# A change to a kernel

A Trainium2 kernel in Tile. Each change is traced through the code before it is run; then its result is given, and at the end why.

## The inputs

From the reference program:

~~~python
kernel_name = 'mk_cond_seq_d4_seqx_r4_36b2bd'
~~~

The reference program's inputs, by name, type and shape:

~~~text
x: float32 [64, 64, 256]
cond_256: float32 [64, 64]
L0_cond_norm_w: float32 [256, 64]
L0_cond_up_w: float32 [2048, 256]
L0_cond_down_w: float32 [256, 1024]
L1_cond_attn_gamma_w: float32 [256, 64]
L1_cond_attn_beta_w: float32 [256, 64]
L1_cond_W_q: float32 [256, 256]
L1_cond_W_k: float32 [256, 256]
L1_cond_W_v: float32 [256, 256]
L1_cond_W_o: float32 [256, 256]
L1_cond_attn_alpha_w: float32 [256, 64]
L1_cond_ffn_gamma_w: float32 [256, 64]
L1_cond_ffn_beta_w: float32 [256, 64]
L1_cond_gate_w: float32 [1024, 256]
L1_cond_hidden_w: float32 [1024, 256]
L1_cond_out_w: float32 [256, 1024]
L1_cond_out_b: float32 [256]
L1_cond_ffn_alpha_w: float32 [256, 64]
L2_cond_weight: float32 [256]
L2_cond_bias: float32 [256]
L2_cond_lin_w: float32 [256, 64]
L2_cond_lin_b: float32 [256]
L3_cond_Wd: float32 [128, 256]
L3_cond_bd: float32 [128]
L3_cond_Wu: float32 [256, 128]
L3_cond_bu: float32 [256]
L3_cond_Wdd: float32 [32768, 64]
L3_cond_bdd: float32 [32768]
L3_cond_Wdu: float32 [32768, 64]
L3_cond_bdu: float32 [32768]
~~~

## The kernel

This version passes the check below. Parts that the changes do not touch are left out, as marked.

~~~python
from contextlib import ExitStack
import concourse.bass as bass
import concourse.tile as tile
from concourse import mybir
from concourse.masks import make_identity
from concourse._compat import with_exitstack
F32 = mybir.dt.float32
F32R = mybir.dt.float32r
BF16 = mybir.dt.bfloat16
AF = mybir.ActivationFunctionType
ALU = mybir.AluOpType
AX = mybir.AxisListType
PSUM = bass.MemoryType.PSUM
DRAM = bass.MemoryType.DRAM
P = 128
NB = 64
L = 64
D = 256
NTOK = NB * L
T = 512
NBLK = NTOK // T
BB = T // L
TT = T // P
FF = 1024
BN = 128
X1 = 5
MAGIC = 12582912.0
V_NORM, V_AG, V_AB, V_AA, V_FG, V_FB, V_FA, V_LIN = range(8)
@with_exitstack
def tile_kernel(ctx: ExitStack, tc, xT, x, condT, cw, upT, downT, qkvT, woT, ghT, outT_w,
                vecs, rows, g1, g2, gb, out):
    nc = tc.nc
    const = ctx.enter_context(tc.tile_pool(name="const", bufs=1))
    wts = ctx.enter_context(tc.tile_pool(name="wts", bufs=1))
    main = ctx.enter_context(tc.tile_pool(name="main", bufs=1))
    dram = ctx.enter_context(tc.tile_pool(name="dram", bufs=1, space=DRAM))
    x1d = dram.tile([NTOK, D], F32, name="x1d")
    x2d = dram.tile([NTOK, D], F32, name="x2d")
    alphad = dram.tile([3, NB, D], F32, name="alphad")
    s1d = dram.tile([2, NB, 128, BN], F32, name="s1d")
    s2d = dram.tile([2, NB, 64, D], F32, name="s2d")
    pools = {}
    side = ExitStack()
    pools["kv"] = side.enter_context(tc.tile_pool(name="kv", bufs=1, side="right"))
    phase = ExitStack()
    pools["a"] = phase.enter_context(tc.tile_pool(name="a", bufs=1))
    pools["ps"] = phase.enter_context(tc.tile_pool(name="psa", bufs=1, space=PSUM))
    pools["tags"] = dict(mm=8)
    uid = [0]
    def bank(tag):
        uid[0] += 1
        tags = pools["tags"]
        if tag not in tags:
            tag = "mm"
        return pools["ps"].tile([P, 512], F32, tag=tag, bufs=tags[tag], name=f"{tag}_{uid[0]}")
    def banks(tag, n):
        uid[0] += 1
        return pools["ps"].tile([P, n, 512], F32, tag=tag, bufs=pools["tags"][tag], name=f"{tag}_{uid[0]}")
    def block(name):
        return main.tile([P, TT, D], F32, tag="x1", bufs=X1, name=name)
    def tok(ap, i):
        return ap[i * T:(i + 1) * T, :].rearrange("(t p) d -> p t d", p=P)
    def mm3(out, l, r, first, last):
        nc.tensor.matmul(out, lhsT=l[0], rhs=r[0], start=first, stop=False)
        nc.tensor.matmul(out, lhsT=l[0], rhs=r[1], start=False, stop=False)
        nc.tensor.matmul(out, lhsT=l[1], rhs=r[0], start=False, stop=last)
    def b3(ap):
        return ap.rearrange("p (b l) -> p b l", l=L)
    ordered = ExitStack()
    ordered.enter_context(tc.manual_schedule(engines={mybir.EngineType.PE, mybir.EngineType.Activation, mybir.EngineType.DVE, mybir.EngineType.Pool}))
    ident = const.tile([P, P], F32, name="ident")
    make_identity(nc, ident)
    nhalf = const.tile([P, TT], F32, name="nhalf")
    nc.gpsimd.memset(nhalf, -0.5)
    ct = const.tile([P, NB], F32, name="ct")
    cwn = main.tile([64, D], F32, tag="st", bufs=2, name="cwn")
    nc.sync.dma_start(out=ct[0:64], in_=condT)
    nc.scalar.dma_start(out=cwn, in_=cw[:, V_NORM, :])
    gl = pools["a"].tile([P, NB], F32, name="gl")
    cv = const.tile([P, 8, 2, NB], F32, name="cv")
    vc = const.tile([P, 7, 2], F32, name="vc")
    w2 = const.tile([P, 2], F32, name="w2")
    par = const.tile([P, 2], F32, name="par")
    def bc(v, c, i, bs=slice(0, BB)):
        n = bs.stop - bs.start
        return cv[:, v, c, i * BB + bs.start:i * BB + bs.stop].unsqueeze(2).broadcast_to([P, n, L])
    def cond_vector(cwv, pb, o=0):
        for c in range(2):
            nc.tensor.matmul(pb[:, o + c * NB:o + (c + 1) * NB], lhsT=cwv[:, c * P:(c + 1) * P], rhs=ct[0:64],
                             start=True, stop=True)
        return pb[:, o:o + 2 * NB].rearrange("p (c b) -> p c b", c=2)
    def cond_norm():
        nc.vector.tensor_scalar(cv[:, V_NORM], cond_vector(cwn, bank("mm")), 1.0, None, ALU.add)
    crest = {}
    def cond_load():
        nc.sync.dma_start(out=vc, in_=vecs)
        bo = crest["bo"] = main.tile([NB, D], F32, tag="xg", bufs=2, name="bo")
        nc.sync.dma_start(out=bo, in_=rows[0:1, :].broadcast_to([NB, D]))
        cwt = crest["w"] = main.tile([P, 4, D], F32, tag="x1", bufs=X1, name="cwt")
        nc.sync.dma_start(out=cwt[0:64], in_=cw[:, 1:5, :])
        nc.sync.dma_start(out=cwt[64:128, 0:3], in_=cw[:, 5:8, :])
    def cond_rest():
        part = const.tile([P, 1], mybir.dt.int32, name="part")
        nc.gpsimd.iota(part, pattern=[[0, 1]], base=0, channel_multiplier=1)
        pbit = const.tile([P, 1], mybir.dt.int32, name="pbit")
        nc.vector.tensor_scalar(pbit, part, 16, None, ALU.bitwise_and)
        pf = const.tile([P, 1], F32, name="pf")
        nc.vector.tensor_copy(pf, pbit)
        nc.vector.tensor_scalar(par[:, 1:2], pf, 1.0 / 16.0, None, ALU.mult)
        nc.vector.tensor_scalar(par[:, 0:1], pf, -1.0 / 16.0, 1.0, ALU.mult, ALU.add)
        nc.vector.tensor_tensor(w2, vc[:, 1, :], vc[:, 1, :], ALU.mult)
        bo = crest["bo"]
        al = main.tile([NB, 3, D], F32, tag="xn", bufs=1, name="al")
        pbs = [bank("mm") for _ in range(4)]
        cwt = crest["w"]
        for k in range(4):
            for c in range(2):
                for h in range(2 if k < 3 else 1):
                    hs = slice(64 * h, 64 * h + 64)
                    nc.tensor.matmul(pbs[h][:, (2 * k + c) * NB:(2 * k + c + 1) * NB],
                                     lhsT=cwt[hs, k, c * P:(c + 1) * P], rhs=ct[hs], start=True, stop=True)
        for h, k in ((0, V_AA - 1), (1, V_FA - 5)):
            hs = slice(64 * h, 64 * h + 64)
            nc.tensor.matmul(pbs[2 + h][:NB, :D], lhsT=ct[hs], rhs=cwt[hs, k], start=True, stop=True)
        src = [pb.rearrange("p (v c b) -> p v c b", c=2, b=NB) for pb in pbs[:2]]
        nc.vector.tensor_copy(cv[:, 1:5], src[0])
        nc.vector.tensor_copy(cv[:, 5:7], src[1][:, 0:2])
        for h in range(2):
            nc.vector.tensor_copy(al[:, h], pbs[2 + h][:NB, :D])
        th = main.tile([P, 2, NB], F32, tag="st", bufs=2, name="th")
        for c in range(2):
            nc.scalar.activation(th[:, c], src[1][:, 2, c], AF.Tanh, bias=vc[:, 3, c:c + 1])
        nc.vector.tensor_tensor(al[:, 2], al[:, 1], bo, ALU.mult)
        nc.gpsimd.dma_start(out=alphad.rearrange("v b d -> b v d"), in_=al)
        for c in range(2):
            nc.vector.tensor_scalar(th[:, c], th[:, c], vc[:, 2, c:c + 1], vc[:, 1, c:c + 1], ALU.add, ALU.mult)
            nc.vector.tensor_scalar(cv[:, V_LIN, c], th[:, c], vc[:, 2, c:c + 1], None, ALU.add)
    class Splitter:
        def __init__(self, eng, *jobs):
            self.eng = eng
            self.todo = [(hi, lo, src.rearrange("(c p) n -> p c n", p=P), c, slice(j, j + step))
                         for hi, lo, src, kc, n, step in jobs for c in range(kc) for j in range(0, n, step)]
            self.there = []
        def load(self):
            if self.todo:
                hi, lo, v, c, js = self.todo.pop(0)
                uid[0] += 1
                st = main.tile([P, 512], F32, tag="st", bufs=2, name=f"st{uid[0]}")[:, :js.stop - js.start]
                nc.sync.dma_start(out=st, in_=v[:, c, js])
                self.there.append((hi[:, c, js], lo[:, c, js], st))
        def turn(self):
            if self.there:
                hi, lo, st = self.there.pop(0)
                nc.scalar.copy(hi, st)
                self.eng.tensor_tensor(lo, st, hi.bitcast(F32), ALU.subtract)
            self.load()
    def two(pool, name, kc, n):
        return [pool.tile([P, kc, n], F32R, name=f"{name}{k}") for k in range(2)]
    qkv = two(wts, "qkv", 2, 3 * D)
    wo = two(wts, "wo", 2, D)
    def rsqrt(ss, scale, eps, name, n=TT):
        ms = main.tile([P, TT], F32, tag="ms", bufs=2, name=f"ms_{name}")
        nc.gpsimd.tensor_scalar(ms[:, :n], ss, scale, eps, ALU.mult, ALU.add)
        rs = main.tile([P, TT], F32, tag="rs", bufs=2, name=f"rs_{name}")
        nc.gpsimd.tensor_tensor(rs[:, :n], ms[:, :n], nhalf[:, :n], ALU.pow)
        return rs
    def rms(xb, name):
        ss = main.tile([P, TT], F32, tag="ss", bufs=2, name=f"ss{name}")
        for t in range(TT):
            junk = main.tile([P, D], F32, tag="junk", bufs=1, name=f"junk{name}_{t}")
            nc.scalar.activation(junk, xb[:, t], AF.Square, accum_out=ss[:, t:t + 1])
        return rsqrt(ss, 1.0 / D, 1e-6, name)
    def parts(name):
        return [main.tile([P, 2, T], F32R, tag=k, bufs=2, name=f"{k}{name}") for k in ("xh", "xl")]
    def split(hl, c, xs, eng=None):
        nc.scalar.copy(hl[0][:, c], xs)
        (eng or nc.vector).tensor_tensor(hl[1][:, c], xs, hl[0][:, c].bitcast(F32), ALU.subtract)
    def norm_tm(xb, rs, name, scalar=False):
        xn = main.tile([P, TT, D], F32, tag="xn", bufs=1, name=f"xn{name}")
        for t in range(TT):
            if scalar:
                nc.scalar.activation(xn[:, t], xb[:, t], AF.Copy, scale=rs[:, t:t + 1])
            else:
                nc.vector.tensor_scalar(xn[:, t], xb[:, t], rs[:, t:t + 1], None, ALU.mult)
        return xn, parts(name)
    def norm_turn(xn, hl, i, c, vg, vb):
        pt = bank("mm")
        for t in range(TT):
            nc.tensor.transpose(pt[:, t * P:(t + 1) * P], xn[:, t, c * P:(c + 1) * P], ident)
        uid[0] += 1
        xg = main.tile([P, T], F32, tag="xg", bufs=2, name=f"xg{uid[0]}")
        nc.vector.tensor_tensor(b3(xg), b3(pt), bc(vg, c, i), ALU.mult)
        nc.gpsimd.tensor_tensor(b3(xg), b3(xg), bc(vb, c, i), ALU.add)
        return lambda: split(hl, c, xg, nc.gpsimd)
    def norm_fm(*args):
        norm_turn(*args)()
    def load_rows(which, tag, i):
        at = pools["bc"].tile([P, TT, D], F32, tag=tag, bufs=1, name=f"rows{which}_{i}")
        for h in range(2):
            src = alphad[which, i * BB:(i + 1) * BB, :].rearrange("(t h) d -> h t d", h=2)[h:h + 1]
            nc.sync.dma_start(out=at[h * 64:(h + 1) * 64], in_=src.broadcast_to([64, TT, D]))
        return at
    GC = 512
    gen_left = [(g, sd, k) for g, sd in ((g1, s1d), (g2, s2d)) for k in range(16384 // (2 * GC))]
    gen_loaded, gen_made, gen_staged, gen_turn = [], [], [], []
    def gen_load():
        if gen_left:
            g, sd, k = gen_left.pop(0)
            ks = slice(k * 2 * GC, (k + 1) * 2 * GC)
            uid[0] += 1
            gt = pools["a"].tile([P, 2 * GC], F32, tag="gt", bufs=4, name=f"gt{uid[0]}")
            nc.sync.dma_start(out=gt, in_=g[:, ks])
            gen_loaded.append((gt, sd.rearrange("s b x y -> b s (x y)")[:, :, ks]))
    def gen_make():
        if gen_loaded:
            gt, dst = gen_loaded.pop(0)
            pb = [bank("gen") for _ in range(2)]
            for s, c in ((0, 0), (1, 1), (0, 1), (1, 0)):
                h = slice(s * 64, (s + 1) * 64)
                nc.tensor.matmul(pb[s][c * 64:(c + 1) * 64], lhsT=gl[h], rhs=gt[h, c * GC:(c + 1) * GC],
                                 start=True, stop=True, tile_position=(64 * s, 64 * c))
            gen_made.append((pb, dst))
    def gen_stage():
        if gen_made:
            pb, dst = gen_made.pop(0)
            uid[0] += 1
            k = len(gen_turn)
            if k == 0:
                gen_turn.append(pools["kv"].tile([P, 2, 2, GC], F32, tag="kb", bufs=2, name="stgs"))
            else:
                gen_turn.append(None)
            stg = gen_turn[0][:, k // 2 % 2] if k % 2 == 0 else \
                pools["kv"].tile([P, 2, GC], F32, tag="qf", bufs=2, name=f"stg{uid[0]}")
            for s in range(2):
                nc.scalar.copy(stg[:, s], pb[s])
            gen_staged.append((stg, dst))
    def gen_store():
        if gen_staged:
            stg, dst = gen_staged.pop(0)
            for c in range(2):
                nc.gpsimd.dma_start(out=dst[:, :, c * GC:(c + 1) * GC], in_=stg[c * 64:(c + 1) * 64])
    def l0(hooks):
        pool = pools["a"]
        up = two(pool, "up", 2, 2 * FF)
        wq = pool.tile([P, 8, D], BF16, name="wq")
        sa = const.tile([P, 2], F32, name="sa")
        sb = const.tile([P, 4], F32, name="sb")
        wm = sb[:, 1:2]
        blk, til = {}, {}
        ups, xfs = {}, {}
        def load_up(j, queue, chunks=slice(0, 2)):
            if j not in ups:
                ups[j] = main.tile([P, 2, 512], F32, tag="x1", bufs=X1, name=f"upst{j}")
            queue.dma_start(out=ups[j][:, chunks],
                            in_=upT.rearrange("(c p) n -> p c n", p=P)[:, chunks, j * 512:(j + 1) * 512])
        def half_hi(j, c):
            nc.scalar.copy(up[0][:, c, j * 512:(j + 1) * 512], ups[j][:, c])
        def half_lo(j, c):
            js = slice(j * 512, (j + 1) * 512)
            nc.vector.tensor_tensor(up[1][:, c, js], ups[j][:, c], up[0][:, c, js].bitcast(F32), ALU.subtract)
        def ternary_load():
            wd = pools["kv"].tile([P, 8, D], F32, tag="kb", bufs=2, name="wd")
            til["wd"] = [wd[:, 4 * j:4 * j + 4] for j in range(2)]
            for j in range(2):
                nc.sync.dma_start(out=til["wd"][j], in_=downT.rearrange("(f p) d -> p f d", p=P)[:, 4 * j:4 * j + 4, :])
        def ternary():
            for j in range(2):
                wj = main.tile([P, 4, D], F32, tag="xn", bufs=1, name=f"wj{j}")
                nc.scalar.activation(wj, til["wd"][j], AF.Abs, accum_out=sa[:, j:j + 1])
            nc.vector.tensor_tensor(sb[:, 0:1], sa[:, 0:1], sa[:, 1:2], ALU.add)
        def ternary_rest():
            wd, ones = til.pop("wd"), til.pop("ones")
            pb = bank("mm")
            nc.tensor.matmul(pb[:, 0:1], lhsT=ones, rhs=sb[:, 0:1], start=True, stop=True)
            nc.vector.tensor_scalar(sb[:, 1:2], pb[:, 0:1], 1.0 / (FF * D), 1e-5, ALU.mult, ALU.max)
            nc.vector.reciprocal(sb[:, 2:3], sb[:, 1:2])
            for j in range(2):
                wj = main.tile([P, 4, D], F32, tag="xn", bufs=1, name=f"wk{j}")
                nc.vector.tensor_scalar(wj, wd[j], sb[:, 2:3], MAGIC, ALU.mult, ALU.add)
                nc.vector.tensor_scalar(wj, wj, -MAGIC, 1.0, ALU.add, ALU.min)
                nc.vector.tensor_scalar(wq[:, 4 * j:4 * j + 4, :], wj, -1.0, None, ALU.max)
        def prep_load(i):
            xf = pool.tile([P, 2, T], F32, tag="xf", bufs=1, name=f"xf{i}")
            xt = block(f"xt{i}")
            xfs[i] = xf
            blk[i] = [xt, None, parts(f"l0_{i}"), None]
            src = xT.rearrange("(c p) t -> p c t", p=P)[:, :, i * T:(i + 1) * T]
            if i == 0:
                H = T // 2
                nc.sync.dma_start(out=xf[:, :, :H], in_=src[:, :, :H])
                load_up(0, nc.sync, slice(0, 1))
                load_up(0, nc.scalar, slice(1, 2))
                nc.sync.dma_start(out=xt, in_=tok(x, i))
                load_up(3, nc.sync)
                load_up(1, nc.sync)
                nc.sync.dma_start(out=xf[:, :, H:], in_=src[:, :, H:])
            else:
                nc.sync.dma_start(out=xf, in_=src)
                nc.sync.dma_start(out=xt, in_=tok(x, i))
        def prep_parts(i, bs=slice(0, BB)):
            xf, hl = xfs[i], blk[i][2]
            ts = slice(bs.start * L, bs.stop * L)
            xss = []
            for c in range(2):
                xs = main.tile([P, T], F32, tag="xg", bufs=2, name=f"xs{i}_{c}_{bs.start}")[:, ts]
                nc.vector.tensor_tensor(b3(xs), b3(xf[:, c, ts]), bc(V_NORM, c, i, bs), ALU.mult)
                xss.append(xs)
            for c in range(2):
                yield
                nc.scalar.copy(hl[0][:, c, ts], xss[c])
                nc.vector.tensor_tensor(hl[1][:, c, ts], xss[c], hl[0][:, c, ts].bitcast(F32), ALU.subtract)
        def prep_scale(i):
            blk[i][1] = rms(blk[i][0], f"l0_{i}")
        def first(tiles):
            for n in tiles:
                til[n] = pool.tile([P, FF], F32, tag="h", bufs=2, name=f"h{n}")
                til[n, 0] = bank("up"), bank("up")
            for k, off in enumerate((FF, 0)):
                o = slice(off, off + 512)
                for c in range(2):
                    for x, w in ((0, 0), (0, 1), (1, 0)):
                        for n in tiles:
                            ts = slice(n % TT * P, (n % TT + 1) * P)
                            nc.tensor.matmul(til[n, 0][k], lhsT=blk[n // TT][2][x][:, c, ts], rhs=up[w][:, c, o],
                                             start=c + x + w == 0, stop=c + x == 2)
        def upper(n, ch, part=None):
            i, t = divmod(n, TT)
            xt, rs, (xh, xl), _ = blk[i]
            ts = slice(t * P, (t + 1) * P)
            if ch == 0 and part is None:
                til[n] = pool.tile([P, FF], F32, tag="h", bufs=2, name=f"h{n}")
            h = til[n]
            if part is None:
                til[n, ch] = pg, pv = bank("up"), bank("up")
                for dst, off in ((pg, FF), (pv, 0)):
                    o = slice(off + ch * 512, off + (ch + 1) * 512)
                    for c in range(2):
                        mm3(dst, (xh[:, c, ts], xl[:, c, ts]), (up[0][:, c, o], up[1][:, c, o]), c == 0, c == 1)
            pg, pv = til.pop((n, ch))
            g = pool.tile([P, 512], F32, tag="g", bufs=2, name=f"g{n}_{ch}")
# ... lines 341 to 343 left out
        def quant(n):
            h = til[n]
            am = pool.tile([P, 4], F32, tag="am", bufs=5, name=f"am{n}")
            nc.vector.tensor_reduce(am[:, 0:1], h, AX.X, ALU.max, apply_absolute_value=True)
            nc.vector.tensor_scalar(am[:, 1:2], am[:, 0:1], 1e-5, 1.0 / 127.0, ALU.max, ALU.mult)
            nc.vector.reciprocal(am[:, 2:3], am[:, 1:2])
            nc.vector.tensor_scalar(h, h, am[:, 2:3], MAGIC, ALU.mult, ALU.add)
            q = pool.tile([P, FF], BF16, tag="q", bufs=3, name=f"q{n}")
            nc.vector.tensor_scalar(q, h, -MAGIC, 127.0, ALU.add, ALU.min)
            qt = pool.tile([P, 8, P], BF16, tag="qt", bufs=4, name=f"qt{n}")
            nc.sync.dma_start_transpose(out=qt, in_=q)
            til[n] = (am, qt)
        def lower(n):
            i, t = divmod(n, TT)
            am, qt = til.pop(n)
            if t == 0:
                blk[i][3] = block(f"x1_{i}")
            xt, x1 = blk[i][0], blk[i][3]
            nc.vector.tensor_scalar(am[:, 3:4], am[:, 1:2], wm, None, ALU.mult)
            py = bank("mm")
            for f in range(8):
                nc.tensor.matmul(py[:, :D], lhsT=qt[:, f, :], rhs=wq[:, f, :], start=f == 0, stop=f == 7)
            nc.vector.scalar_tensor_tensor(x1[:, t], py[:, :D], am[:, 3:4], xt[:, t], ALU.mult, ALU.add)
            if t == TT - 1:
                nc.gpsimd.dma_start(out=tok(x1d, i), in_=x1)
                del blk[i]
        def warm(n):
            pb = bank("mm")
            for _ in range(n):
                nc.tensor.transpose(pb[:, :P], ident, ident)
        for c in range(2):
            load_up(2, nc.scalar, slice(c, c + 1))
        prep_load(0)
        nc.sync.dma_start(out=ct[64:128], in_=condT)
        til["ones"] = pool.tile([P, P], F32, name="ones")
        nc.scalar.activation(sa, nhalf[:, 0:2], AF.Gelu)
        nc.gpsimd.memset(til["ones"], 1.0)
        warm(12)
        half_hi(2, 0)
        cond_norm()
        warm(10)
        for c, _ in enumerate(prep_parts(0, slice(0, BB // 2))):
            if c == 1:
                half_hi(2, 1)
# ... lines 388 to 392 left out
        prep_scale(0)
        nc.vector.tensor_scalar(gl, ct, 0.1, None, ALU.mult)
        for c in range(2):
            half_hi(3, c)
            half_lo(3, c)
        for _ in prep_parts(0, slice(BB // 2, BB)):
            pass
        for c in range(2):
# ... lines 401 to 404 left out
        N = NBLK * TT
        visits = (5, 8, 11, 15, 18, 22, 25, 29)
        for n in range(N + 2):
            if n < N:
                if n > 1:
                    upper(n, 0)
                if n in visits:
                    for _ in range(4):
                        gen_make()
                        gen_stage()
                for _ in range(0 if n == 0 else 2 if n in visits and (n + 3 in visits or n == visits[-1]) else 1):
                    gen_load()
                    gen_store()
                upper(n, 1)
                if n == 0:
                    ternary_load()
                if n == 1:
                    ternary()
                if n == 2:
                    ternary_rest()
                if n % TT == 0 and n // TT + 1 < NBLK:
                    prep_load(n // TT + 1)
                if n % TT == 1 and n // TT + 1 < NBLK:
                    for _ in prep_parts(n // TT + 1):
                        pass
                if n % TT == 2 and n // TT + 1 < NBLK:
                    prep_scale(n // TT + 1)
            if n == N - 1:
                quant(n)
            for hook in hooks.get(n, ()):
                hook()
            if n < N - 1:
# ... lines 437 to 441 left out
    def a_start(i):
        a_load(i)
        a_begin(i)
        a_scale(i)
    def a_load(i):
        x1 = block(f"ax1_{i}")
        nc.sync.dma_start(out=x1, in_=tok(x1d, i))
        ablk[i] = dict(x1=x1)
    def a_begin(i):
        ablk[i]["rs"] = rms(ablk[i]["x1"], f"a{i}")
    def a_scale(i):
        ablk[i]["n"] = norm_tm(ablk[i]["x1"], ablk[i]["rs"], f"a{i}")
    def a_norm(i, c):
        norm_fm(*ablk[i]["n"], i, c, V_AG, V_AB)
    def a_val(i, tp):
        kv, vx = pools["kv"], pools["vx"]
        xh, xl = ablk[i]["n"][1]
        pv = bank("mm")
        for u in range(2):
            ts = slice((2 * tp + u) * P, (2 * tp + u + 1) * P)
            for c in range(2):
                mm3(pv[:, u * D:(u + 1) * D], (xh[:, c, ts], xl[:, c, ts]),
# ... lines 464 to 469 left out
        vb = kv.tile([P, TT, 2, 8, 32], F32, tag="vb", bufs=2, name=f"vb{i}")
# ... lines 471 to 474 left out
        ablk[i]["qf"] = kv.tile([P, 2, T], F32, tag="qf", bufs=2, name=f"qf{i}")
        ablk[i]["kb"] = kv.tile([P, 2, BB, 2, L], F32, tag="kb", bufs=2, name=f"kb{i}")
    def a_qk(i, m, which):
        xh, xl = ablk[i]["n"][1]
        dst = bank("mm")
        o = slice(which * D + m * P, which * D + (m + 1) * P)
        for c in range(2):
            mm3(dst, (qkv[0][:, c, o], qkv[1][:, c, o]), (xh[:, c], xl[:, c]), c == 0, c == 1)
        if which == 0:
            nc.scalar.copy(ablk[i]["qf"][:, m], dst)
        else:
            for e in range(2):
                nc.scalar.activation(ablk[i]["kb"][:, m, :, e, :], b3(dst), AF.Copy, scale=par[:, e:e + 1])
    def a_ahead(i, k):
        [lambda: a_norm(i, 0), lambda: a_norm(i, 1), lambda: a_val(i, 0), lambda: a_val(i, 1),
         lambda: a_qk(i, 0, 1), lambda: a_qk(i, 0, 0), lambda: a_qk(i, 1, 1), lambda: a_qk(i, 1, 0)][k]()
    def a_score(w):
        i, tp = w // 2, w % 2
        pool = pools["b"]
        qf, kb = ablk[i]["qf"], ablk[i]["kb"]
# ... lines 495 to 505 left out
        units[w] = dict(pS=pS, ex=[], pts=[], mx=pool.tile([P, 2, 32], F32, tag="mx", bufs=2, name=f"mx{w}"))
    def a_shift(w, e):
        pool, U = pools["b"], units[w]
        sv = U["pS"][:, 2 * e:2 * e + 2].rearrange("p j (a l) -> p (j a) l", l=L)
        ms = U["mx"][:, 0, 16 * e:16 * e + 16]
        nc.vector.tensor_reduce(ms, sv, AX.X, ALU.max)
        ex = pool.tile([P, 16, L], F32, tag="ex2", bufs=2, name=f"ex{w}_{e}")
        nc.vector.tensor_tensor(ex, sv, ms.unsqueeze(2).broadcast_to([P, 16, L]), ALU.subtract)
        U["ex"].append(ex)
    def a_exp(w, e):
        ex = units[w]["ex"][e]
        nc.scalar.activation(ex, ex, AF.Exp, scale=0.25)
    def a_sum(w, e):
        pool, U = pools["b"], units[w]
        nc.vector.tensor_reduce(U["mx"][:, 1, 16 * e:16 * e + 16], U["ex"][e], AX.X, ALU.add)
    def a_recip(w):
        pool, U = pools["b"], units[w]
        rz = U["rz"] = pool.tile([P, 4, 4, 2], F32, tag="rz", bufs=2, name=f"rz{w}")
        nc.vector.reciprocal(rz, U["mx"][:, 1].rearrange("p (j a h) -> p a j h", j=4, h=2))
    def a_rows(w):
        rp = units[w]["rp"] = pools["b"].tile([P, 32, 16], F32, tag="rp", bufs=1, name=f"rp{w}")
        nc.scalar.copy(rp, units[w]["rz"].rearrange("p a j h -> p (a j h)").unsqueeze(2).broadcast_to([P, 32, 16]))
    def a_turn(w, e):
        U = units[w]
        pv = U["ex"][e].rearrange("p (b h) l -> p b (h l)", h=2)
        pt = pools["b"].tile([P, 2, 512], F32, tag="pts", bufs=2, name=f"pts{w}_{e}")
# ... lines 532 to 540 left out
    def a_weigh(w):
        i, tp = w // 2, w % 2
        pool = pools["b"]
        U = units.pop(w)
        pts, rp = U["pts"], U["rp"]
        po, vb = bank("po"), ablk[i]["vb"]
        for u in range(2):
            for m in range(2):
                for h in range(2):
                    o = (2 * u + m) * P + h * 64
                    for j in range(4):
                        nc.tensor.matmul(po[32 * j:32 * (j + 1), o:o + 64],
                                         lhsT=vb[:, 2 * tp + u, h, 4 * m + j, :], rhs=pts[j // 2][:, j % 2, o:o + 64],
                                         start=True, stop=True, tile_position=(0, 32 * j))
        of = pool.tile([P, 512], F32, tag="of", bufs=1, name=f"of{w}")
# ... lines 556 to 561 left out
    def a_parts(w):
        pool = pools["b"]
        of = units.pop((w, "f"))
        oh = pool.tile([P, 512], F32R, tag="oh", bufs=3, name=f"oh{w}")
        ol = pool.tile([P, 512], F32R, tag="ol", bufs=3, name=f"ol{w}")
        nc.scalar.copy(oh, of)
        (nc.vector if w == 2 * NBLK - 1 else nc.gpsimd).tensor_tensor(ol, of, oh.bitcast(F32), ALU.subtract)
        units[w, "o"] = (oh, ol)
    def a_project(w):
        i, tp = w // 2, w % 2
        oh, ol = (o.rearrange("p (u c q) -> p u c q", u=2, c=2) for o in units.pop((w, "o")))
        if tp == 0:
            ablk[i]["x2"] = block(f"ax2_{i}")
        x1, at, x2 = ablk[i]["x1"], ablk[i]["at"], ablk[i]["x2"]
        py = bank("mm")
        for u in range(2):
            for c in range(2):
                mm3(py[:, u * D:(u + 1) * D], (oh[:, u, c], ol[:, u, c]), (wo[0][:, c], wo[1][:, c]),
                    c == 0, c == 1)
        dst = x2[:, 2 * tp:2 * tp + 2]
        nc.vector.tensor_tensor(dst, py.rearrange("p (t d) -> p t d", d=D), at[:, 2 * tp:2 * tp + 2], ALU.mult)
        nc.gpsimd.tensor_tensor(dst, dst, x1[:, 2 * tp:2 * tp + 2], ALU.add)
        if tp == 1:
            nc.gpsimd.dma_start(out=tok(x2d, i), in_=x2)
            del ablk[i]
    fblk, fun = {}, {}
    def f_start(i):
        f_load(i)
        f_begin(i)
        f_scale(i)
    def f_load(i):
        x2 = block(f"fx2_{i}")
        nc.sync.dma_start(out=x2, in_=tok(x2d, i))
        fblk[i] = dict(x2=x2)
    def f_begin(i):
        fblk[i]["rs"] = rms(fblk[i]["x2"], f"f{i}")
    def f_scale(i):
        fblk[i]["n"] = norm_tm(fblk[i]["x2"], fblk[i]["rs"], f"f{i}", i > 0)
    def f_norm(i, c):
        norm_fm(*fblk[i]["n"], i, c, V_FG, V_FB)
    def f_rows(i):
        fblk[i]["at"] = load_rows(1, "alpha", i)
        fblk[i]["ab"] = load_rows(2, "ab", i)
    def f_base(i):
        x2, ab = fblk[i]["x2"], fblk[i]["ab"]
        for tp in range(TT // 2):
            s = slice(2 * tp, 2 * tp + 2)
            nc.gpsimd.tensor_tensor(x2[:, s], x2[:, s], ab[:, s], ALU.add)
    def f_products(n):
        i, f = divmod(n, 8)
        gh = pools["gh"]
        xh, xl = fblk[i]["n"][1]
        pg, pv = bank("gh"), bank("gh")
        for dst, off in ((pg, 0), (pv, FF)):
            o = slice(off + f * P, off + (f + 1) * P)
            for c in range(2):
                mm3(dst, (gh[0][:, c, o], gh[1][:, c, o]), (xh[:, c], xl[:, c]), c == 0, c == 1)
        return pg, pv
    def f_inner(n):
        pg, pv = f_products(n)
        sg = main.tile([P, T], F32, tag="st", bufs=2, name=f"sg{n}")
        nc.scalar.activation(sg, pg, AF.Silu)
        nc.vector.tensor_tensor(sg, pv, sg, ALU.mult)
        return sg
    def f_keep(n):
        pg, pv = f_products(n)
        nc.scalar.copy(room[n][:, 0], pg)
        nc.vector.tensor_copy(room[n][:, 1], pv)
    def f_silu(n):
        nc.scalar.activation(room[n][:, 0], room[n][:, 0], AF.Silu)
    def f_kept(n):
        g, v = room[n][:, 0], room[n][:, 1]
        nc.vector.tensor_tensor(g, v, g, ALU.mult)
        return g
    def f_parts(n, sg):
        pool = pools["b"]
        h_hi = pool.tile([P, T], F32R, tag="oh", bufs=3, name=f"hhi{n}")
        h_lo = pool.tile([P, T], F32R, tag="ol", bufs=3, name=f"hlo{n}")
        nc.scalar.copy(h_hi, sg)
        nc.vector.tensor_tensor(h_lo, sg, h_hi.bitcast(F32), ALU.subtract)
        fun[n] = (h_hi, h_lo)
    def f_outer(n, tiles=range(TT)):
        i, f = divmod(n, 8)
        h_hi, h_lo = fun[n]
        wout = pools["wout"]
        if f == 0:
            fblk[i]["acc"] = [bank("acc") for _ in range(2)]
        acc = fblk[i]["acc"]
        for t in tiles:
            ts = slice(t * P, (t + 1) * P)
            mm3(acc[t // 2][:, (t % 2) * D:(t % 2 + 1) * D], (h_hi[:, ts], h_lo[:, ts]),
                (wout[0][:, f], wout[1][:, f]), f == 0 and t % 2 == 0, f == 7 and t % 2 == 1)
    def f_scaled(i, k):
        B = fblk[i]
        if k == 0:
            B["x3"] = block(f"x3_{i}")
            B["st"] = pools["c"].tile([P, TT, 6], F32, tag="bst", bufs=2, name=f"bst{i}")
            B["mv"] = pools["c"].tile([P, TT, 2], F32, tag="bmv", bufs=2, name=f"bmv{i}")
        s = slice(2 * k, 2 * k + 2)
        nc.vector.tensor_tensor(B["x3"][:, s], B["acc"][k].rearrange("p (t d) -> p t d", d=D), B["at"][:, s], ALU.mult)
    def f_added(i, k):
        B = fblk[i]
        s = slice(2 * k, 2 * k + 2)
        nc.vector.tensor_tensor(B["x3"][:, s], B["x3"][:, s], B["x2"][:, s], ALU.add)
    def f_stats(i, k):
        B = fblk[i]
        for t in (2 * k, 2 * k + 1):
            nc.vector.bn_stats(B["st"][:, t], B["x3"][:, t])
            nc.vector.bn_aggr(B["mv"][:, t], B["st"][:, t])
    def f_center(i, tiles, rs):
        B, n, t0 = fblk[i], len(tiles), tiles[0]
        nm = pools["c"].tile([P, TT], F32, tag="nm", bufs=2, name=f"nm{i}_{t0}")
        nc.vector.scalar_tensor_tensor(nm[:, :n], B["mv"][:, t0:t0 + n, 0], -1.0, rs[:, :n], ALU.mult, ALU.mult)
        for k, t in enumerate(tiles):
            nc.scalar.activation(B["x3"][:, t], B["x3"][:, t], AF.Identity, bias=nm[:, k:k + 1], scale=rs[:, k:k + 1])
    def f_weights(i, which):
        pool = pools["c"]
        B = fblk[i]
        B[which] = []
        for k in range(2):
            bs = slice(i * BB + 4 * k, i * BB + 4 * k + 4)
            if which == "wd":
                w = pool.tile([P, 4, 2, BN], F32, tag="wd", bufs=4, name=f"wd{i}_{k}")
                for c in range(2):
                    nc.sync.dma_start(out=w[:, :, c, :], in_=s1d[c, bs].rearrange("b d n -> d b n"))
            else:
                w = pool.tile([P, 4, D], F32, tag="wu", bufs=4, name=f"wu{i}_{k}")
# ... lines 689 to 691 left out
    def f_common(i, which, k):
        w = fblk[i][which][k]
        if which == "wd":
            w = w.rearrange("p b c n -> p b (c n)")
        row = pools["bias"][:, int(which == "wu")]
        for h in range(2):
            nc.gpsimd.tensor_tensor(w[:, 2 * h:2 * h + 2], w[:, 2 * h:2 * h + 2],
                                    row.unsqueeze(1).broadcast_to([P, 2, D]), ALU.add)
    def f_adapt(i, c):
        B = fblk[i]
        if c == 0:
            B["x4"] = pools["c"].tile([P, 2, T], F32, tag="x4", bufs=2, name=f"x4_{i}")
        pt = bank("mm")
        for t in range(TT):
            nc.tensor.transpose(pt[:, t * P:(t + 1) * P], B["x3"][:, t, c * P:(c + 1) * P], ident)
        nc.vector.scalar_tensor_tensor(b3(B["x4"][:, c]), b3(pt), w2[:, c:c + 1], bc(V_LIN, c, i),
                                       ALU.mult, ALU.add)
    def f_turn(i, k):
        B = fblk[i]
        if k == 0:
            B["x4"] = pools["c"].tile([P, 2, T], F32, tag="x4", bufs=2, name=f"x4_{i}")
        pt = bank("gh")
        for c in range(2):
            for u in range(2):
                nc.tensor.transpose(pt[:, (2 * c + u) * P:(2 * c + u + 1) * P],
                                    B["x3"][:, 2 * k + u, c * P:(c + 1) * P], ident)
        H = T // 2
        for c in range(2):
            nc.vector.scalar_tensor_tensor(
                b3(B["x4"][:, c, k * H:(k + 1) * H]), b3(pt[:, c * H:(c + 1) * H]), w2[:, c:c + 1],
                cv[:, V_LIN, c, i * BB + 4 * k:i * BB + 4 * k + 4].unsqueeze(2).broadcast_to([P, 4, L]),
                ALU.mult, ALU.add)
    def f_down(i, half=None):
        B = fblk[i]
        if half in (None, 0):
            B["dn"] = pools["c"].tile([P, T], F32, tag="dn", bufs=1, name=f"dn{i}")
        b0, b1 = (0, BB) if half is None else (half * BB // 2, (half + 1) * BB // 2)
        pd = bank("mm" if half is None else "acc")
        for b in range(b0, b1):
            for c in range(2):
                for s in range(2):
                    nc.tensor.matmul(pd[s * 64:(s + 1) * 64, (b - b0) * L:(b - b0 + 1) * L],
                                     lhsT=B["wd"][b // 4][:, b % 4, c, s * 64:(s + 1) * 64],
                                     rhs=B["x4"][:, c, b * L:(b + 1) * L], start=c == 0, stop=c == 1,
                                     tile_position=(0, 64 * s))
        nc.scalar.activation(B["dn"][:, b0 * L:b1 * L], pd[:, :(b1 - b0) * L], AF.Relu, bias=vc[:, 5, 0:1])
    def f_up_products(i, half=None, between=lambda pus: None):
        B = fblk[i]
        b0, b1 = (0, BB) if half is None else (half * BB // 2, (half + 1) * BB // 2)
        pus = []
        for c in range(2):
            pu = bank("mm" if half is None else "gh")
            pus.append(pu)
            for b in range(b0, b1):
                for s in range(2):
                    o = c * P + s * 64
                    nc.tensor.matmul(pu[s * 64:(s + 1) * 64, (b - b0) * L:(b - b0 + 1) * L],
                                     lhsT=B["wu"][b // 4][:, b % 4, o:o + 64],
                                     rhs=B["dn"][:, b * L:(b + 1) * L], start=True, stop=True,
                                     tile_position=(0, 64 * s))
            if c == 0:
                between(pus)
        return pus
    def f_up_store(i, pus, half=None, chunks=range(2)):
        B = fblk[i]
        if half in (None, 0) and chunks[0] == 0:
            B["yo"] = pools["c"].tile([P, 2, T], F32, tag="yo", bufs=1, name=f"yo{i}") if i + 1 < NBLK else \
                main.tile([P, 2, T], F32, tag="xn", bufs=1, name=f"yo{i}")
        yo, n = B["yo"], T if half is None else T // 2
        o = 0 if half is None else half * n
        for c in chunks:
            nc.vector.scalar_tensor_tensor(yo[:, c, o:o + n], pus[c][:, :n], vc[:, 4, c:c + 1], B["x4"][:, c, o:o + n],
                                           ALU.add, ALU.add)
            nc.sync.dma_start(out=out[c * P:(c + 1) * P, i * T + o:i * T + o + n], in_=yo[:, c, o:o + n])
    def f_last(i):
        B = fblk[i]
        def outer(k):
            for n in (8 * i + 6, 8 * i + 7):
                f_outer(n, range(2 * k, 2 * k + 2))
        def root(k):
            return rsqrt(B["mv"][:, 2 * k:2 * k + 2, 1], 1.0, 1e-5, f"ln{i}_{k}", 2)
        outer(0)
        f_scaled(i, 0)
        f_added(i, 0)
        f_stats(i, 0)
        rs = root(0)
        outer(1)
        f_scaled(i, 1)
        f_added(i, 1)
        f_down(i - 1)
        f_center(i, range(0, 2), rs)
        f_stats(i, 1)
        rs = root(1)
        pus = f_up_products(i - 1)
        f_turn(i, 0)
        f_center(i, range(2, 4), rs)
        f_down(i, 0)
        f_turn(i, 1)
        f_up_store(i - 1, pus)
        f_down(i, 1)
        f_up_store(i, f_up_products(i, 0), 0)
        f_up_store(i, f_up_products(i, 1), 1)
    vx = pools["vx"] = pools["kv"].tile([P, TT, 2, 8, 32], F32, name="vx")
    nc.gpsimd.memset(vx, 0.0)
    splits = Splitter(nc.vector, (qkv[0], qkv[1], qkvT, 2, 3 * D, 256), (wo[0], wo[1], woT, 2, D, 256))
    hooks = {3: [cond_load], 4: [cond_rest], 7: [splits.load]}
    for n in range(8, 16):
        hooks[n] = [splits.turn]
    last = NBLK * TT
    turned = []
    def turn_ahead(c):
        turned.append(norm_turn(*ablk[1]["n"], 1, c, V_AG, V_AB))
    hooks[last - 7] = [lambda: a_load(0)]
    hooks[last - 6] = [lambda: a_begin(0)]
    hooks[last - 5] = [lambda: a_scale(0), lambda: a_load(1)]
    hooks[last - 4] = [lambda: a_norm(0, 0), lambda: a_begin(1)]
    hooks[last - 3] = [lambda: a_norm(0, 1)]
    hooks[last - 2] = [lambda: a_scale(1), lambda: a_load(2)]
    hooks[last - 1] = [lambda: a_ahead(0, 2), lambda: a_ahead(0, 3), lambda: a_ahead(0, 4), lambda: turn_ahead(0)]
    hooks[last] = [lambda: a_ahead(0, 5), lambda: turned[0](), lambda: turn_ahead(1), lambda: a_ahead(0, 6), lambda: a_ahead(0, 7)]
    hooks[last + 1] = [lambda: turned[1](), lambda: a_begin(2)]
    l0(hooks)
    phase.close()
    fw = ctx.enter_context(tc.tile_pool(name="fw", bufs=1, reuse_waits="tile"))
    pools["b"] = pools["bc"] = ctx.enter_context(tc.tile_pool(name="b", bufs=1, reuse_waits="tile"))
    phase = ExitStack()
    pools["ps"] = phase.enter_context(tc.tile_pool(name="psb", bufs=1, space=PSUM, reuse_waits="tile"))
    pools["tags"] = dict(S=1, mm=4)
    pools["gh"] = two(fw, "gh", 2, 2 * FF)
    pools["wout"] = two(fw, "wout", 8, D)
    splits = Splitter(nc.gpsimd, (*pools["gh"], ghT, 2, 2 * FF, 512), (*pools["wout"], outT_w, 8, D, 256))
    splits.load()
    N = NBLK * 8
    W = 2 * NBLK
    def rooms():
        kv = pools["kv"]
        k0 = kv.tile([P, 2, 2, T], F32, tag="kb", bufs=2, name="keep0")
        k1 = kv.tile([P, 2, T], F32, tag="qf", bufs=2, name="keep1")
        return [k0[:, 0], k0[:, 1], k1]
    def a_norm_turn(i, c):
        if i < NBLK:
            return norm_turn(*ablk[i]["n"], i, c, V_AG, V_AB)
        return norm_turn(*fblk[0]["n"], 0, c, V_FG, V_FB)
    late = []
    for w in range(W):
        i, tp = divmod(w, 2)
        todo = [lambda k=k: a_ahead(i + 1, k) for k in ((2, 3, 4) if tp == 0 else (5, 6, 7))]
        if i + 1 == NBLK:
            if tp == 0:
                room = rooms()
            todo = [lambda: f_keep(0), lambda: f_keep(1)] if tp == 0 else [lambda: f_keep(2), lambda: a_turn(w, 0)]
            todo.append((lambda: None) if tp == 0 else (lambda: f_silu(0)))
        a_score(w)
        a_shift(w, 0)
# ... lines 846 to 890 left out
    pools["ps"] = ctx.enter_context(tc.tile_pool(name="psc", bufs=1, space=PSUM, reuse_waits="tile"))
# ... lines 892 to 903 left out
    a_parts(W - 1)
    f_outer(0)
    s4 = f_inner(4)
    f_parts(2, s2)
    f_outer(1)
    f_parts(3, s3)
    f_rows(0)
    f_start(1)
    a_project(W - 1)
    f_outer(2)
    f_parts(4, s4)
    f_outer(3)
    side.close()
    pools["c"] = ctx.enter_context(tc.tile_pool(name="c", bufs=1, side="right", reuse_waits="tile"))
    bias = pools["bias"] = pools["c"].tile([P, 2, D], F32, name="bias")
    gbt = pools["c"].tile([P, 4, D], F32, tag="yo", bufs=1, name="gbt")
    nc.sync.dma_start(out=gbt, in_=gb)
    late = []
    for n in range(5, N):
        i, f = divmod(n, 8)
        more = i + 1 < NBLK
        for rest in late:
            rest()
        late = []
        if i > 0 and f == 2:
            f_added(i - 1, 1)
            f_stats(i - 1, 1)
            rln = rsqrt(fblk[i - 1]["mv"][:, :, 1], 1.0, 1e-5, f"ln{i - 1}")
        sg = f_inner(n)
        if i > 0 and f in (4, 5):
            f_adapt(i - 1, f - 4)
        if more and f in (5, 6):
            late = [norm_turn(*fblk[i + 1]["n"], i + 1, f - 5, V_FG, V_FB)]
        up = i - 2 if more and f == 7 else i - 2 if not more and f == 0 else -1
        if up >= 0:
            def between(pus):
                f_up_store(up, pus, chunks=range(1))
                if more:
                    f_down(i - 1)
            pus = f_up_products(up, between=between)
            f_up_store(up, pus, chunks=range(1, 2))
        elif more and i > 0 and f == 7:
            f_down(i - 1)
        f_parts(n, sg)
        f_outer(n - 2) if n > 5 else None
        if n == 6:
            for k in range(2):
                nc.vector.scalar_tensor_tensor(bias[:, k], gbt[:, 2 * k + 1], 0.1, gbt[:, 2 * k], ALU.mult, ALU.add)
        if i > 0:
            if f == 1:
                for k in range(2):
# ... lines 955 to 957 left out
            if f == 2:
                f_center(i - 1, range(TT), rln)
        if i > 0 and more:
            if f == 0:
                f_load(i + 1)
            if f == 1:
                f_begin(i + 1)
            if f == 3:
                f_scale(i + 1)
        if f == 2 and i > 0:
            f_rows(i)
        if f == (6 if more else 1):
            f_weights(i, "wd")
        if f == (7 if more else 1):
            f_weights(i, "wu")
        if more and f == 7:
            f_common(i, "wd", 0)
            f_base(i)
        if i > 0 and f == 0:
            f_common(i - 1, "wd", 1)
        if i > 0 and f in (3, 4):
            f_common(i - 1, "wu", f - 3)
        if not more:
            if f == 4:
                f_base(i)
            if f in (5, 6):
                f_common(i, "wd", f - 5)
                f_common(i, "wu", f - 5)
    f_last(NBLK - 1)
    ordered.close()
def kernel(x, cond_256, L0_cond_norm_w, L0_cond_up_w, L0_cond_down_w, L1_cond_attn_gamma_w,
# ... lines 989 to 996 left out
    def col(v):
        v = np.asarray(v)
        if v.shape[0] == P:
            return np.stack([v, v], axis=1)
        return v.reshape(2, P).T
# ... lines 1002 to 1009 left out
    def gmat(w, n0, n1):
        wt = np.asarray(w).reshape(n0, n1, 64).transpose(2, 1, 0).reshape(64, 2, n0 * n1 // 2)
        return wt.transpose(1, 0, 2).reshape(P, n0 * n1 // 2)
# ... lines 1013 to 1026 left out
    args = {k: nc.dram_tensor(f"in_{k}", v.shape, mybir.dt.from_np(v.dtype), kind="ExternalInput").ap()
            for k, v in arrays.items()}
    args["out"] = nc.dram_tensor("out_y", (D, NTOK), F32, kind="ExternalOutput").ap()
# ... lines 1030 to 1035 left out
~~~

## The check

Each version is built for the chip and then run in the instruction-level simulator with its race detector on. The run must end, and the outputs must be finite and agree with the reference within bounds. A version can fail by a data race, a semaphore race, a deadlock, NaN or inf, wrong values, a read of memory that it has not written, or a refusal by the build. The simulator fills memory that was never written with NaN and refuses most reads of bytes that still belong to an earlier tile. Tile gives a tile its slot at its first write; tiles of one tag take their slots in the order in which the code first writes them, while other ready work may be reordered; a deadlock over slots is found when the kernel is built.

## Change 1, to the kernel above

~~~diff
--- before.py
+++ after.py
@@ -202,7 +202,7 @@
         return at
     GC = 512
     gen_left = [(g, sd, k) for g, sd in ((g1, s1d), (g2, s2d)) for k in range(16384 // (2 * GC))]
-    gen_loaded, gen_made, gen_staged, gen_turn = [], [], [], []
+    gen_loaded, gen_made, gen_staged, gen_halves, gen_count = [], [], [], [], [0]
     def gen_load():
         if gen_left:
             g, sd, k = gen_left.pop(0)
@@ -224,13 +224,11 @@
         if gen_made:
             pb, dst = gen_made.pop(0)
             uid[0] += 1
-            k = len(gen_turn)
+            k = gen_count[0]
+            gen_count[0] += 1
             if k == 0:
-                gen_turn.append(pools["kv"].tile([P, 2, 2, GC], F32, tag="kb", bufs=2, name="stgs"))
-            else:
-                gen_turn.append(None)
-            stg = gen_turn[0][:, k // 2 % 2] if k % 2 == 0 else \
-                pools["kv"].tile([P, 2, GC], F32, tag="qf", bufs=2, name=f"stg{uid[0]}")
+                gen_halves.append(pools["kv"].tile([P, 2, 2, GC], F32, tag="kb", bufs=2, name="stgs"))
+            stg = pools["kv"].tile([P, 2, GC], F32, tag="qf", bufs=2, name=f"stg{k}") if k % 2 else gen_halves[0][:, k // 2 % 2]
             for s in range(2):
                 nc.scalar.copy(stg[:, s], pb[s])
             gen_staged.append((stg, dst))
@@ -286,17 +284,18 @@
             blk[i] = [xt, None, parts(f"l0_{i}"), None]
             src = xT.rearrange("(c p) t -> p c t", p=P)[:, :, i * T:(i + 1) * T]
             if i == 0:
-                H = T // 2
-                nc.sync.dma_start(out=xf[:, :, :H], in_=src[:, :, :H])
-                load_up(0, nc.sync, slice(0, 1))
-                load_up(0, nc.scalar, slice(1, 2))
-                nc.sync.dma_start(out=xt, in_=tok(x, i))
-                load_up(3, nc.sync)
-                load_up(1, nc.sync)
-                nc.sync.dma_start(out=xf[:, :, H:], in_=src[:, :, H:])
+                nc.sync.dma_start(out=xf[:, :, :T // 2], in_=src[:, :, :T // 2])
             else:
                 nc.sync.dma_start(out=xf, in_=src)
                 nc.sync.dma_start(out=xt, in_=tok(x, i))
+        def rest_load():
+            xt, xf = blk[0][0], xfs[0]
+            nc.gpsimd.tensor_copy(xt[0:64, 0, 0:1], cwn[:, 0:1])
+            nc.sync.dma_start(out=xt, in_=tok(x, 0))
+            load_up(3, nc.sync)
+            load_up(1, nc.sync)
+            nc.sync.dma_start(out=xf[:, :, T // 2:], in_=xT.rearrange("(c p) t -> p c t", p=P)[:, :, T // 2:T])
+            nc.sync.dma_start(out=ct[64:128], in_=condT)
         def prep_parts(i, bs=slice(0, BB)):
             xf, hl = xfs[i], blk[i][2]
             ts = slice(bs.start * L, bs.stop * L)
@@ -374,10 +373,12 @@
         for c in range(2):
             load_up(2, nc.scalar, slice(c, c + 1))
         prep_load(0)
-        nc.sync.dma_start(out=ct[64:128], in_=condT)
         til["ones"] = pool.tile([P, P], F32, name="ones")
         nc.scalar.activation(sa, nhalf[:, 0:2], AF.Gelu)
         nc.gpsimd.memset(til["ones"], 1.0)
+        rest_load()
+        for c in range(2):
+            load_up(0, nc.scalar, slice(c, c + 1))
         warm(12)
         half_hi(2, 0)
         cond_norm()
@@ -585,6 +586,7 @@
             nc.gpsimd.dma_start(out=tok(x2d, i), in_=x2)
             del ablk[i]
     fblk, fun = {}, {}
+    KEPT = (8 * NBLK - 4, 8 * NBLK - 3)
     def f_start(i):
         f_load(i)
         f_begin(i)
@@ -635,8 +637,13 @@
         return g
     def f_parts(n, sg):
         pool = pools["b"]
-        h_hi = pool.tile([P, T], F32R, tag="oh", bufs=3, name=f"hhi{n}")
-        h_lo = pool.tile([P, T], F32R, tag="ol", bufs=3, name=f"hlo{n}")
+        if n in KEPT:
+            if n == KEPT[0]:
+                fun["kept"] = parts("kept")
+            h_hi, h_lo = (k[:, n - KEPT[0]] for k in fun["kept"])
+        else:
+            h_hi = pool.tile([P, T], F32R, tag="oh", bufs=3, name=f"hhi{n}")
+            h_lo = pool.tile([P, T], F32R, tag="ol", bufs=3, name=f"hlo{n}")
         nc.scalar.copy(h_hi, sg)
         nc.vector.tensor_tensor(h_lo, sg, h_hi.bitcast(F32), ALU.subtract)
         fun[n] = (h_hi, h_lo)
@@ -765,28 +772,30 @@
             nc.sync.dma_start(out=out[c * P:(c + 1) * P, i * T + o:i * T + o + n], in_=yo[:, c, o:o + n])
     def f_last(i):
         B = fblk[i]
-        def outer(k):
-            for n in (8 * i + 6, 8 * i + 7):
-                f_outer(n, range(2 * k, 2 * k + 2))
+        def outer(k, steps):
+            for f in steps:
+                f_outer(8 * i + f, range(2 * k, 2 * k + 2))
         def root(k):
             return rsqrt(B["mv"][:, 2 * k:2 * k + 2, 1], 1.0, 1e-5, f"ln{i}_{k}", 2)
-        outer(0)
+        outer(0, (6,))
+        outer(1, (4,))
+        outer(0, (7,))
         f_scaled(i, 0)
         f_added(i, 0)
         f_stats(i, 0)
         rs = root(0)
-        outer(1)
+        outer(1, (5, 6, 7))
         f_scaled(i, 1)
         f_added(i, 1)
-        f_down(i - 1)
         f_center(i, range(0, 2), rs)
         f_stats(i, 1)
         rs = root(1)
+        f_down(i - 1)
+        f_turn(i, 0)
         pus = f_up_products(i - 1)
-        f_turn(i, 0)
         f_center(i, range(2, 4), rs)
+        f_turn(i, 1)
         f_down(i, 0)
-        f_turn(i, 1)
         f_up_store(i - 1, pus)
         f_down(i, 1)
         f_up_store(i, f_up_products(i, 0), 0)
@@ -794,7 +803,7 @@
     vx = pools["vx"] = pools["kv"].tile([P, TT, 2, 8, 32], F32, name="vx")
     nc.gpsimd.memset(vx, 0.0)
     splits = Splitter(nc.vector, (qkv[0], qkv[1], qkvT, 2, 3 * D, 256), (wo[0], wo[1], woT, 2, D, 256))
-    hooks = {3: [cond_load], 4: [cond_rest], 7: [splits.load]}
+    hooks = {3: [cond_load], 6: [cond_rest], 7: [splits.load]}
     for n in range(8, 16):
         hooks[n] = [splits.turn]
     last = NBLK * TT
@@ -945,7 +954,8 @@
         elif more and i > 0 and f == 7:
             f_down(i - 1)
         f_parts(n, sg)
-        f_outer(n - 2) if n > 5 else None
+        if n > 5:
+            f_outer(n - 2, range(2 if n - 2 in KEPT else TT))
         if n == 6:
             for k in range(2):
                 nc.vector.scalar_tensor_tensor(bias[:, k], gbt[:, 2 * k + 1], 0.1, gbt[:, 2 * k], ALU.mult, ALU.add)
~~~

### Trace

1. Hunks in the diff's order.
- `gen_stage`: `gen_turn` becomes `gen_halves` plus `gen_count`; tags "kb" and "qf".
- `prep_load(0)`: keeps only the first half of xf. The loads of xt, upst3, upst1, the xf second half and ct[64:128] move to `rest_load`, behind a Pool copy of `cwn[:, 0:1]` into xt. upst0 is loaded by two ACT-queue DMAs after `rest_load`. Tag "x1".
- `KEPT` and `f_parts`: steps 60 and 61 take tags "xh"/"xl" instead of "oh"/"ol".
- `f_last`: order of `f_outer`, `f_down`, `f_turn`, `f_up_products`; banks "acc", "mm", "gh"; tile "dn".
- hooks: `cond_rest` moves from n=4 to n=6; `cond_load` stays at 3.
- main loop: `f_outer(n - 2, range(2 ...))` for 60 and 61.

2. `gen_stage`. Does the new counter select the same buffers? k=0 allocates stgs and uses half 0; k=1 goes to "qf"; k=2 uses half 1; k=3 "qf"; k=4 half 0. Before, `len(gen_turn)` grew by one per call, giving the same k. Names stg1, stg3 and so on stay distinct. Identical behaviour.

3. Start loads. Who writes xt first? `nc.gpsimd.tensor_copy(xt[0:64, 0, 0:1], cwn[:, 0:1])`: 64 partitions, both operands in SBUF, F32, so legal for Pool. cwn is written by `nc.scalar.dma_start(out=cwn, ...)` well before, and Tile tracks that read. The full DMA into xt then overwrites the copied column, ordered as a write after a write. "x1" tiles in order of first write: upst2, xt0, upst3, upst1, upst0, which is five for X1=5. Previously the five were upst2, upst0, xt0, upst3, upst1. No sixth is needed before a release.

4. Readers of the moved data. `cond_norm` uses `ct[0:64]`, loaded at the top. `gl` reads all of ct, after `rest_load` in the code. `prep_parts(0, slice(0, BB // 2))` reads xf columns 0 to 255, and the second call reads 256 to 511, loaded in `rest_load`. `half_hi(2, 0)` reads upst2, loaded earlier. Lines 388 to 392 and 401 to 404 are left out, yet all upst tiles are loaded ahead of them. These reads have writers.

5. KEPT. NBLK = 4096/512 = 8, so KEPT = (60, 61), block 7, f = 4 and 5. `parts("kept")` takes one of two "xh"/"xl" slots. Could it displace live data? Block 7's parts come from `f_scale(7)` at n=51 and live until `f_inner(63)`. Block 6's are last read by `f_products(55)`, so that slot is free at n=60. `k[:, 0]` and `k[:, 1]` are [P, T] in F32R, as `f_outer` slices them.

6. Accumulation sums. n=62 runs `f_outer(60, range(2))` and n=63 runs `f_outer(61, range(2))`, so acc[0] gets f=4 and 5; `outer(0, (6,))` and `outer(0, (7,))` finish it. acc[1] has f=0..3, then 4 from `outer(1, (4,))`, then 5, 6, 7. Start is only at f=0, t even, and stop at f=7, t odd. Each bank gets all eight terms, and the two groups lie in separate banks, so the zero-region rule on the Trainium skill's PSUM page is not crossed.

7. `f_last` order. Does dn (bufs=1) close a cycle? `f_up_products(6)` reads dn6 on PE before `f_down(7, 0)` writes dn7, so it is released. ACT order is center(0,2), relu of block 6, center(2,4), relu of block 7. `f_turn(7, 0)` needs center(0,2) only, and `f_down(7, 0)` reads x4 columns 0 to 255 from that turn. The two "mm" banks of pus are held until `f_up_store(6)`, and no other "mm" bank is asked for between. Lines 892 to 903, with the tag counts, are left out, but the sequence frees each bank in order. No cycle shows.

8. The `cond_rest` move. What does `cond_load` hold from n=3 on? `bo` is `main.tile([NB, D], F32, tag="xg", bufs=2, name="bo")`, first written by a DMA in that hook. Its only reader is `nc.vector.tensor_tensor(al[:, 2], al[:, 1], bo, ALU.mult)` in `cond_rest`. Before the change that ran at n=4; now it runs at n=6. What asks for "xg" between?

9. Trips by hand. n=1 (`n % TT == 1`): `prep_parts(1)` uses two "xg" tiles and frees both. n=3: bo takes one slot. n=4: `prep_load(2)`, no "xg". n=5: 5 % 4 = 1 and 5//4 + 1 = 2 < 8, so `prep_parts(2)` runs. Its first loop writes `xs2_0_0` and `xs2_1_0` by two DVE multiplies before the first `yield`; only afterwards do the ACT copies and DVE subtracts read them.

10. Slots at n=5: bo holds one and `xs2_0_0` takes the other. The multiply for `xs2_1_0` then needs a release. `xs2_0_0` is released only after its DVE subtract, which the code writes after that multiply. bo is released only after the DVE multiply of `cond_rest` at n=6, later still. Can DVE reorder? `tc.manual_schedule(engines={... DVE ...})` is entered before all this and closed at the end, so DVE keeps code order. Can the xs tiles precede bo? Tiles of one tag are first written in code order, and bo comes at n=3. Both releases therefore stand behind the blocked multiply on the same engine.

11. Weighing. Steps 2 to 7 close. Steps 8 to 10 give a wait cycle over the two "xg" slots that holds on every schedule, since three tiles are live at once in an in-order DVE stream. The build finds slot deadlocks, so it would be met before any value is computed. The expected result is a deadlock over tag "xg", caused by moving `cond_rest` past `prep_parts(2)`.

Verdict before the run: it deadlocks (chance of passing: 4 in 100).

### Result

The version deadlocked.

~~~text
DeadlockException: Deadlock detected!
Tile xf3_876 (needed by I-880, InstDMACopy from kernel.py::289) is waiting for a slot of tag 'xf' of pool 'a' (bufs=1); all of that tag's slots are held by xf2_477.
Tile gt81_851 (needed by I-852, InstDMACopy from kernel.py::212) is waiting for a slot of tag 'gt' of pool 'a' (bufs=4); all of that tag's slots are held by gt45_568, gt46_572, gt52_639, gt62_755.
Tile xs2_1_0_595 (needed by I-596, InstTensorTensor from kernel.py::305) is waiting for a slot of tag 'xg' of pool 'main' (bufs=2); all of that tag's slots are held by bo_426, xs2_0_0_593.
Tile mm_58_686 (needed by I-702, InstMatmult from kernel.py::124) is waiting for a slot of tag 'mm' of pool 'psa' (bufs=8); all of that tag's slots are held by mm_49_611, mm_50_622, mm_51_623, mm_53_643, mm_54_644, mm_55_683, mm_56_684, mm_57_685.
If the tiles on a line above must be live at the same time, raise bufs= for their tag or give some of them another tag.
  line 1040, in kernel: with tile.TileContext(nc) as tc:
~~~

## Trying a fix

Step 10 found it: bo_426 and xs2_0_0_593 hold both "xg" slots while xs2_1_0_595 waits at I-596. Loading at n=5, after prep_parts(2), shortens bo's hold and keeps cond_rest at n=6.

~~~diff
--- before.py
+++ after.py
@@ -804,5 +804,5 @@
     nc.gpsimd.memset(vx, 0.0)
     splits = Splitter(nc.vector, (qkv[0], qkv[1], qkvT, 2, 3 * D, 256), (wo[0], wo[1], woT, 2, D, 256))
-    hooks = {3: [cond_load], 6: [cond_rest], 7: [splits.load]}
+    hooks = {5: [cond_load], 6: [cond_rest], 7: [splits.load]}
     for n in range(8, 16):
         hooks[n] = [splits.turn]
~~~

Hooks at n=5 follow prep_parts(2), so both xs2 tiles have their readers before bo; prep_parts(3) comes at n=9, after cond_rest. The "x1" tag now writes xt2 before cwt, with likely at most xt0, xt1, x1_0, xt2 and cwt live, exactly five. The left-out lower calls and a fault hidden in f_last or the kept parts are the remaining risks. Chance of passing: 86 in 100.

The patched version passed the check.

The pass confirms that the later load breaks the slot cycle, and that no further fault shows in the check with the rest of the change in place; the patched version was not run on a chip. It cures the fault and keeps `6: [cond_rest]`. It gives up the early start of the `cond_load` DMAs, which now have one trip before their use instead of three. Moving only `bo` would keep the others at n=3; that was not run. The forecast's "x1" count guessed at left-out lines.

## Why change 1 failed

The deciding rule is that a slot is granted at its tile's first write, as the check's description says, and freed only after the tile's last use. Before the change, `4: [cond_rest]` read `bo` one trip ahead of `prep_parts(2)`, so that step found both slots free. The other lines of the message are likely consequences of the stalled DVE stream.

On a chip. The build stops while the instructions are being ordered, so no program exists and nothing reaches a chip.

The trace in hindsight. Steps 8 to 10 decided it, and they hold. Step 10 infers in-order DVE from `manual_schedule`, and the message agrees with that inference. Step 3's claim that no sixth "x1" tile is needed rests partly on left-out lines, and step 7 on left-out tag counts. The failing build could not settle step 7's claim. The patched version ran to the end with these hunks in place, so its pass agrees with both claims, and with the KEPT sums of step 6, though no run tested any of these hunks alone.

To carry over. When a consumer is moved to a later loop trip, list every tile it holds and count each request for that tile's tag in the trips between; two slots cannot serve a step that writes two tiles before freeing either, when one slot is held by a tile whose last reader comes after that step on the same in-order engine.
